# A change to a kernel

A Trainium2 kernel in raw Bass. Each change is traced through the code before it is run; then its result is given, and at the end why.

## The inputs

The reference program's inputs, by name, type and shape:

~~~text
L0_attn_x: float32 [1, 2048, 128]
L0_attn_Wq: float32 [128, 128]
L0_attn_bq: float32 [128]
L0_attn_Wk: float32 [128, 128]
L0_attn_bk: float32 [128]
L0_attn_Wv: float32 [128, 128]
L0_attn_bv: float32 [128]
L0_attn_Wo: float32 [128, 128]
L0_attn_bo: float32 [128]
L0_ffn_router_w: float32 [8, 128]
L0_ffn_expert_gate: float32 [8, 128, 256]
L0_ffn_expert_up: float32 [8, 128, 256]
L0_ffn_expert_down: float32 [8, 256, 128]
L0_ffn_shared_gate: float32 [128, 256]
L0_ffn_shared_up: float32 [128, 256]
L0_ffn_shared_down: float32 [256, 128]
~~~

## The kernel

This version passes the check below. Parts that the changes do not touch are left out, as marked.

~~~python
import struct
from contextlib import ExitStack
import concourse.bass as bass
# ... lines 4 to 9 stand in the diff
P = 128
BLK = 512
TPB = BLK // P
# ... lines 13 to 15 left out
PARTS = 3
LEAD = 8
BANKS = 3
PREPARE = ("x_in", "q_in", "k_in", "v_in")
# ... lines 20 to 24 left out
RING = 8
def make_plan(NB, G):
# ... lines 27 to 34 left out
    step_end, at = {}, 0
# ... lines 36 to 38 left out
    plan, job, pending = [], 0, []
# ... lines 40 to 65 left out
    for kind in PREPARE:
        put((kind, 0))
    unit = quad = 0
    before = 0
# ... lines 70 to 72 left out
        background = [(k, B + 1) for k in PREPARE if B + 1 < NB] + finish
# ... lines 74 to 97 left out
    put(("keep", G * B + G - 1))
    return plan, finish
def block_kernel(nc, x, Wq, bq, Wk, bk, Wv, bv, Wo, bo, router_w, w_gate, w_up, w_down,
                 s_gate, s_up, s_down, out):
    _, T, D = x.shape
    H, HD = 16, 8
    G = H // 4
    NB, NT = T // BLK, T // P
# ... lines 106 to 111 stand in the diff
    VC = HD + 1
    assert D == P and H * HD == D and STACK + PARTS <= KROWS
    plan, tail = make_plan(NB, G)
# ... lines 115 to 146 stand in the diff
        return [it for it in plan if it[0] == kind].index(item) + 1
    ctx = ExitStack()
    with ctx:
        def sb(name, shape, dt):
            return ctx.enter_context(nc.sbuf_tensor(name, shape, dt))
        def sem(name):
            return ctx.enter_context(nc.semaphore(name))
        ident = sb("ident", [P, P], F32)
        ident_bf = sb("ident_bf", [P, P], BF16)
        mask_qk = sb("mask_qk", [P, P], BF16)
        x_sb = sb("x_sb", [P, NT, D], F32)
        xT = sb("xT", [P, 2, BLK], F32)
        wT = sb("wT", [P, 4, D], F32)
        r_nat = sb("r_nat", [E, D], F32)
        rT = sb("rT", [P, E], F32)
        bias_qk = sb("bias_qk", [P, 2], F32)
        bias_vo = sb("bias_vo", [P, 2, D], F32)
        qk_f = sb("qk_f", [P, 2, 2, BLK], F32)
        qk_parts = sb("qk_parts", [P, 2, 2, PARTS, BLK], BF16)
        q_stack = sb("q_stack", [P, 2, H, BLK], BF16)
        k_stack = sb("k_stack", [P, NB, H, BLK], BF16)
# ... lines 168 to 171 left out
        max_parts = sb("max_parts", [P, 2, TPB, PARTS, 4], BF16)
        max_rows = sb("max_rows", [PARTS * 4, 2, BLK], BF16)
        oT = sb("oT", [P, 2, G, BLK], F32)
        w_nat = oT[:, 0, 0, :].rearrange("p (i d) -> p i d", i=4)
        denom_inv = sb("denom_inv", [P, H], F32)
        o_norm = sb("o_norm", [P, H, HD], F32)
        o_normT = sb("o_normT", [P, P], F32)
        y_res = sb("y_res", [P, D], F32)
        stats = sb("stats", [P, 6], F32)
# ... lines 181 to 191 stand in the diff
        best = sb("best", [P, TPB], F32)
# ... lines 193 to 205 stand in the diff
        def bank(it):
            if it == ("x_in", 0):
                return out_ps[:, :]
            if it == ("v_in", 0):
                return score_ps[:, 0, 0, :]
            return ring_ps[:, turn_of[it] % BANKS, :]
        x_loaded = [sem(f"x_loaded{b}") for b in range(NB)]
        proj_loaded = sem("proj_loaded")
        bias_loaded = sem("bias_loaded")
        moe_loaded = sem("moe_loaded")
# ... lines 216 to 218 left out
        consts_ready = sem("consts_ready")
# ... lines 220 to 246 left out
        values_done = sem("values_done")
# ... lines 248 to 254 left out
        y_made = sem("y_made")
        var1_ready = sem("var1_ready")
        rstd1_ready = sem("rstd1_ready")
        var2_ready = sem("var2_ready")
        rstd2_ready = sem("rstd2_ready")
        x1_turned = sem("x1_turned")
        x1T_kept = sem("x1T_kept")
        logits_read = sem("logits_read")
# ... lines 263 to 277 stand in the diff
        STACKED = 16
        CLEARED = 16
        units_before = {B: sum(1 for it in plan if it[0] == "probs" and it[2] < B) for B in range(NB + 1)}
        def last_quad(s):
            B, g = divmod(s, G)
            return next(it[1:] for it in plan if it[0] == "values" and it[2:] == (B, g, TPB * (B + 1) - 1))
        @block.sync
        def _(sp):
            for i, w in enumerate((Wq, Wk, Wv, Wo)):
                sp.dma_start(w_nat[:, i, :], w).then_inc(proj_loaded, 16)
            sp.dma_start(r_nat[:, :], router_w).then_inc(proj_loaded, 16)
# ... lines 289 to 295 left out
            def stack_q(b):
                sp.wait_ge(q_filled, min(b, 1) + 1)
                if b >= 2:
                    sp.wait_ge(exp_in_ready, units_before[b - 1])
                    sp.dma_start(q_stack[STACK:STACK + PARTS, b % 2, :, :],
                                 q_stack[STACK + PARTS:STACK + 2 * PARTS, b % 2, :, :]).then_inc(q_stacked[b], 16)
                sp.wait_ge(q_sent[b], 16)
                rows = parts_dram[0, b].rearrange("a (o d h) t -> o (a d) (h t)", o=1, d=HD)
                sp.dma_start(q_stack[0:STACK, b % 2, :, :],
                             rows.to_broadcast([PARTS, PARTS * HD, H * BLK])).then_inc(q_stacked[b], 16)
            def stack_k(b):
                sp.wait_ge(k_filled, b + 1)
                sp.wait_ge(k_sent[b], 16)
                for r in range(PARTS):
                    rows = parts_dram[1, b, r].rearrange("(o d h) t -> o d (h t)", o=1, d=HD)
                    sp.dma_start(k_stack[r * PARTS * HD:(r + 1) * PARTS * HD, b, :, :],
                                 rows.to_broadcast([PARTS, HD, H * BLK])).then_inc(k_stacked[b], 16)
            send(0, 0)
# ... lines 314 to 322 stand in the diff
            for it in plan:
                if it[0] == "v_in" and it[1] >= 1:
                    send(0, it[1])
# ... lines 326 to 328 left out
                elif it[0] == "maxrows":
                    s = it[1]
                    B, g = divmod(s, G)
# ... lines 332 to 342 stand in the diff
            pool.memset(mask_qk[:, :], 0.0).then_inc(pool_step, 1)
            pool.wait_ge(pool_step, 2)
            pool.affine_select(out=ident[:, :], in_=ident[:, :], compare_op=ALU.not_equal, fill=1.0,
                               base=0, pattern=[[-1, P]], channel_multiplier=1).then_inc(pool_step, 1)
            pool.wait_ge(pool_step, 3)
            pool.tensor_copy(ident_bf[:, :], ident[:, :]).then_inc(pool_step, 1)
            pool.affine_select(out=mask_qk[:, :], in_=mask_qk[:, :], compare_op=ALU.is_ge, fill=MASKED,
                               base=0, pattern=[[-1, P]], channel_multiplier=1).then_inc(pool_step, 1)
            pool.wait_ge(pool_step, 5)
            for b in range(NB):
                ones_pair = k_stack[64:96, b, :, :].bitcast(F32)
                pool.memset(ones_pair, ONES_PAIR).then_inc(k_filled, 1)
                pool.wait_ge(k_filled, b + 1)
                if b == 0:
                    pool.memset(v_aug[:, :, :], 1.0).then_inc(consts_ready, 1)
                    pool.wait_ge(consts_ready, 1)
                    pool.memset(q_stack[64:96, 1, :, :].bitcast(F32), 0.0).then_inc(q_filled, 1)
# ... lines 360 to 365 stand in the diff
            pool.wait_ge(pool_step, steps)
            pool.wait_ge(bias_loaded, 64)
            for it in plan:
                kind = it[0]
                if kind == "v_in":
                    b = it[1]
                    pool.wait_ge(x_turned, b + 1)
                    here = x_sb[:, TPB * b:TPB * b + TPB, :]
                    pool.tensor_tensor(here, here, bias_vo[:, 1:2, :].to_broadcast([P, TPB, D]),
                                       ALU.add).then_inc(bo_added, 1)
                elif kind == "probs":
                    _, n, B, g, j, i = it
                    if i == 3 and j >= TPB * B:
                        pool.wait_ge(probs_ready, n + 1)
                        first = (n - 3) % RING
                        square = probs[:, first:first + 4, 0:P]
                        pool.affine_select(out=square, in_=square, compare_op=ALU.is_ge, fill=0.0, base=0,
                                           pattern=[[0, 4], [1, P]], channel_multiplier=-1).then_inc(probs_masked, 1)
                elif kind == "out_proj":
                    T0 = it[1]
# ... lines 386 to 394 stand in the diff
            for i, bias in enumerate((bq, bk)):
                act.dma_start(bias_qk[:, i:i + 1], bias.rearrange("(h d) -> d h", d=HD),
                              allow_slow_non_contiguous=True).then_inc(bias_loaded, 16)
            for i, bias in enumerate((bv, bo)):
                act.dma_start(bias_vo[:, i, :], bias.rearrange("(a d) -> a d", a=1).to_broadcast([P, D])
                              ).then_inc(bias_loaded, 16)
            act.wait_ge(w_turned, 1)
            for i in range(2):
                act.activation(wT[:, i, :].rearrange("p (d h) -> p d h", d=HD),
                               score_ps[:, 1, 0, i * D:(i + 1) * D].rearrange("p (h d) -> p d h", d=HD), ACT.Copy).then_inc(w_kept, 1)
            act.activation(wT[:, 2:4, :], score_ps[:, 1, 0, 2 * D:4 * D].rearrange("p (i d) -> p i d", i=2), ACT.Copy).then_inc(w_kept, 1)
            act.wait_ge(w_turned, 2)
            act.activation(rT[:, :], score_ps[:, 1, 1, 0:E], ACT.Copy).then_inc(w_kept, 1)
            act.wait_ge(bias_loaded, 64)
            for it in plan:
# ... lines 410 to 420 left out
                elif kind == "probs":
# ... lines 422 to 426 left out
                    act.activation(probs[:, n % RING, 0:w], bank(it)[:, 0:w], ACT.Exp,
                                   scale=SCALE).then_inc(probs_ready, 1)
                elif kind == "maxrows":
# ... lines 430 to 433 left out
                    act.activation(max_rows[:, s % 2, :], bank(it)[0:4 * PARTS, :], ACT.Copy).then_inc(max_rows_kept, 1)
                elif kind == "keep":
                    s = it[1]
                    B, g = divmod(s, G)
                    act.wait_ge(values_done, upto("values", ("values", *last_quad(s))))
                    if B >= 2:
                        act.wait_ge(heads_turned, TPB * (B - 1))
                    act.activation(oT[:, B % 2, g, :], out_ps[:, :], ACT.Copy).then_inc(out_kept, 1)
                elif kind == "out_turn":
                    act.wait_ge(out_turned, it[1] + 1)
                    if it[1] >= 1:
                        act.wait_ge(out_projected, it[1])
                    act.activation(o_normT[:, :], bank(it)[:, 0:P], ACT.Copy).then_inc(out_turn_kept, 1)
                elif kind == "x_turn":
# ... lines 448 to 474 stand in the diff
            def link(ins):
                chain[0] += 1
                ins.then_inc(dve_step, 1)
                dve.wait_ge(dve_step, chain[0])
            def moments_of(which, t, src):
                link(dve.bn_stats(stats[:, :], src))
                link(dve.bn_aggr(moments[:, which, t, :], stats[:, :]))
                return dve.tensor_scalar(rstd[:, which, t:t + 1], moments[:, which, t, 1:2], LN_EPS, None, ALU.add)
            def normalised(which, t, dst, src):
                return dve.tensor_scalar(dst, src, moments[:, which, t, 0:1], rstd[:, which, t:t + 1],
                                         ALU.subtract, ALU.mult)
            dve.memset(q_stack[64:96, 0, :, :].bitcast(F32), 0.0).then_inc(q_filled, 1)
            dve.wait_ge(bias_loaded, 64)
            for it in plan:
# ... lines 489 to 521 left out
                elif kind == "negmax":
                    s = it[1]
                    B = s // G
# ... lines 525 to 560 left out
                elif kind == "route":
                    b = it[1]
                    dve.wait_ge(logits_ready, b + 1)
                    dve.tensor_copy(logits[:, :, :], bank(it)[:, 0:TPB * E].rearrange("p (t e) -> p t e", e=E)).then_inc(logits_read, 1)
                    dve.wait_ge(logits_read, b + 1)
                    if b >= 1:
                        dve.wait_ge(xs_ready, b)
                    dve.tensor_reduce(out=top[:, :], in_=logits[:, :, :], axis=AX.X, op=ALU.max).then_inc(top_ready, 1)
                    dve.wait_ge(top_ready, b + 1)
                    spread = lambda v: v.rearrange("p (t a) -> p t a", a=1).to_broadcast([P, TPB, E])
                    link(dve.tensor_tensor(rank[:, :, :], logits[:, :, :], spread(top[:, :]), ALU.is_equal))
                    if b == 0:
                        dve.wait_ge(consts_ready, 1 + E)
# ... lines 574 to 633 stand in the diff
            mm, turn = pe.matmul, pe.transpose
            pe.wait_ge(pool_step, 5)
            pe.wait_ge(proj_loaded, 16 * 5)
            for i in range(4):
                last = turn(score_ps[:, 1, 0, i * P:(i + 1) * P], w_nat[:, i, :], ident[:, :])
            last.then_inc(w_turned, 1)
            turn(score_ps[:, 1, 1, 0:E], r_nat[:, :], ident[0:E, 0:E]).then_inc(w_turned, 1)
            def wait_bank(it):
                u = turn_of[it] - BANKS
                if u < 0:
                    return
# ... lines 645 to 654 stand in the diff
                    b = it[1]
                    if b >= 1:
                        wait_bank(it)
                    pe.wait_ge(x_loaded[b], 16)
                    for t in range(TPB):
                        last = turn(bank(it)[:, t * P:(t + 1) * P], x_sb[:, TPB * b + t, :], ident[:, :])
                    last.then_inc(x_turned, 1)
                elif kind in ("q_in", "k_in"):
# ... lines 663 to 669 left out
                elif kind == "v_in":
# ... lines 671 to 673 left out
                    for t in range(TPB):
                        last = mm(bank(it)[:, t * P:(t + 1) * P], xT[:, b % 2, t * P:(t + 1) * P], wT[:, 2, :],
# ... lines 676 to 736 left out
                elif kind == "heads_turn":
# ... lines 738 to 741 left out
                    for g in range(G):
                        last = turn(bank(it)[:, g * P:(g + 1) * P], oT[:, B % 2, g, t * P:(t + 1) * P], ident[:, :])
# ... lines 744 to 748 left out
                elif kind == "out_proj":
                    wait_bank(it)
                    pe.wait_ge(out_turn_kept, it[1] + 1)
                    mm(bank(it)[:, 0:D], o_normT[:, :], wT[:, 3, :], start=True, stop=True).then_inc(out_projected, 1)
                elif kind == "x_turn":
# ... lines 754 to 756 left out
                    for t in range(TPB):
                        last = turn(bank(it)[:, t * P:(t + 1) * P], x_sb[:, TPB * b + t, :], ident[:, :])
                    last.then_inc(x1_turned, 1)
                elif kind == "route":
                    b = it[1]
                    wait_bank(it)
                    pe.wait_ge(x1T_kept, b + 1)
                    for t in range(TPB):
# ... lines 765 to 802 stand in the diff
_OUTS = [((1, 2048, 128), 'float32')]
def kernel(**inputs):
# ... lines 805 to 810 left out
    for name in _INS:
        a = _np.ascontiguousarray(inputs[name])
        arrays[f"in_{name}_dram"] = a
        args.append(nc.dram_tensor(f"in_{name}_dram", a.shape, _mybir.dt.from_np(a.dtype), kind="ExternalInput").ap())
    for i, (shape, dtype) in enumerate(_OUTS):
        dt = _mybir.dt.from_np(_np.dtype(dtype))
        args.append(nc.dram_tensor(f"out_{i}_dram", shape, dt, kind="ExternalOutput").ap())
# ... lines 818 to 821 left out
~~~

## The check

Each version is built for the chip and then run in the instruction-level simulator with its race detector on. The run must end, and the outputs must be finite and agree with the reference within bounds. A version can fail by a data race, a semaphore race, a deadlock, NaN or inf, wrong values, a read of memory that it has not written, or a refusal by the build. The simulator fills memory that was never written with NaN and refuses most reads of bytes that still belong to an earlier tile. The race detector takes semaphore waits and drains, with what follows from them, as order. Queue order serves between TensorE's matmuls and transposes, except in the row-tile case below; on another engine it does not order a compute instruction's write after an earlier compute instruction's read, whatever the distance. It also counts as data races, when nothing orders them, two engines on one PSUM bank and 32-partition quadrant, reads included; two matmuls from different row tiles of one tiling mode into one bank and quadrant; and two Pool instructions in which different Q7 cores both read or both write the same 16 partitions, the cores being counted from each operand's start partition. A wait on an engine's compute instruction covers its earlier compute instructions. Most reads of SBUF or PSUM bytes last written under another tensor's name are refused, padding included.

## Change 1, to the kernel above

~~~diff
--- before.py
+++ after.py
@@ -4,6 +4,8 @@
 from concourse import mybir
 F32 = mybir.dt.float32
 BF16 = mybir.dt.bfloat16
+F16 = mybir.dt.float16
+I32 = mybir.dt.int32
 ALU = mybir.AluOpType
 ACT = mybir.ActivationFunctionType
 AX = mybir.AxisListType
@@ -106,6 +108,7 @@
     E, _, FF = w_gate.shape
     FC = FF // P
     NE = E + 1
+    NX = (T + E * (P - 1)) // P
     SCALE = float(HD) ** -0.5
     STACK = PARTS * PARTS * HD
     KROWS = 96
@@ -115,32 +118,27 @@
     n_jobs = sum(1 for i in plan if i[0] == "scores")
     n_units = sum(1 for i in plan if i[0] == "probs")
     n_quads = sum(1 for i in plan if i[0] == "values")
-    route0 = [("x_turn", 0), ("route", 0), ("xs_turn", 0)]
-    first_q3 = [i for i, it in enumerate(plan) if it[0] == "values" and it[2] == NB - 1][NB * 4]
-    later = [i for i, it in enumerate(plan) if it[0] == "values" and i > first_q3]
-    for n, piece in enumerate(route0):
-        plan.insert(later[20 + 3 * n] + n, piece)
+    first = [i for i, it in enumerate(plan) if it[0] == "values" and it[2] == NB - 1]
+    for n, piece in enumerate((k, b) for b in range(NB - 1) for k in ("x_turn", "route")):
+        plan.insert(first[-14 + 2 * n] + n, piece)
+    shared = [(k, b, *f) for b in range(NB) for k, f in (("shared", (0,)), ("shared", (1,)), ("shared_out", ()))]
     moe = []
+    for piece in tail:
+        moe += [piece] + ([shared.pop(0)] if piece[0] != "norm1" and len(shared) > 5 else [])
+    for piece in (("x_turn", NB - 1), ("route", NB - 1), ("positions",), ("order",)):
+        moe += [piece] + [shared.pop(0)]
+        if piece[0] == "route":
+            moe += [shared.pop(0)]
+    assert len(shared) == 0, shared
+    for k in range(-3, NX + 1):
+        for kind, lag in (("sorted_in", 3), ("gate_up", 2), ("hid_turn", 0), ("expert_out", -1)):
+            if 0 <= k + lag < NX:
+                moe.append((kind, k + lag))
     for b in range(NB):
-        background = list(tail) if b == 0 else []
-        route = [("x_turn", b + 1), ("route", b + 1), ("xs_turn", b + 1)] if b + 1 < NB else []
-        for e in range(NE):
-            moe.append(("hidden", b, e))
-            if (b, e) != (0, 0):
-                moe.append(("down", *((b, e - 1) if e else (b - 1, NE - 1))))
-                if e == 0:
-                    moe.append(("moments2", b - 1))
-            if e == 1 and b:
-                moe.append(("norm2", b - 1))
-            for _ in range(2):
-                if background:
-                    moe.append(background.pop(0))
-            if e in (3, 5, 7) and route:
-                moe.append(route.pop(0))
-    moe += [("down", NB - 1, NE - 1), ("moments2", NB - 1), ("norm2", NB - 1)]
+        moe += [("moments2", b), ("norm2", b)]
     plan = plan + moe
     ring_kinds = ("probs", "q_in", "k_in", "x_in", "v_in", "maxrows", "heads_turn", "out_turn", "out_proj",
-                  "x_turn", "route", "xs_turn", "down")
+                  "x_turn", "route", "shared_out", "positions", "order", "sorted_in", "hid_turn", "expert_out")
     ring_items = [it for it in plan if it[0] in ring_kinds and it not in (("x_in", 0), ("v_in", 0))]
     turn_of = {it: n for n, it in enumerate(ring_items)}
     def upto(kind, item):
@@ -181,11 +179,9 @@
         moments = sb("moments", [P, 2, TPB, 2], F32)
         rstd = sb("rstd", [P, 2, TPB], F32)
         minus_half = sb("minus_half", [P, TPB], F32)
-        wg = sb("wg", [P, NE, FF], F32)
-        wu = sb("wu", [P, NE, FF], F32)
+        w_gu = sb("w_gu", [P, NE, 2 * FF], F32)
         wd = sb("wd", [P, NE, FC, D], F32)
         x1T = xT
-        xsT = qk_f[:, 0, :, :]
         xs = qk_f[:, 1, 0, :].rearrange("p (t d) -> p t d", t=TPB)
         logits = sb("logits", [P, TPB, E], F32)
         top = sb("top", [P, TPB], F32)
@@ -193,13 +189,41 @@
         rank = sb("rank", [P, TPB, E], F32)
         order = sb("order", [P, E], F32)
         score = sb("score", [P, TPB], F32)
-        half_hot = sb("half_hot", [P, 2, TPB, E], F32)
-        after = q_stack[:, :, :, :].rearrange("p a h t -> p (a h t)").bitcast(F32)
-        sig = after[:, 0:2 * BLK].rearrange("p (a n) -> p a n", a=2)
-        hid = after[:, 2 * BLK:6 * BLK].rearrange("p (a n) -> p a n", a=4)
-        acc = after[:, 6 * BLK:8 * BLK].rearrange("p (a t d) -> p a t d", a=2, t=TPB)
-        y_out = after[:, 8 * BLK:10 * BLK].rearrange("p (a t d) -> p a t d", a=2, t=TPB)
+        hot = sb("hot", [P, NT, E], BF16)
+        hot_before = sb("hot_before", [P, NT + 1, E], BF16)
+        after_q = q_stack[:, :, :, :].rearrange("p a h t -> p (a h t)").bitcast(F32)
+        after_k = k_stack[:, :, :, :].rearrange("p b h t -> p (b h t)").bitcast(F32)
+        def carve(region, shapes):
+            at, made = 0, []
+            for *shape, dt in shapes:
+                n = 1
+                for d in shape:
+                    n *= d
+                words = n // 2 if dt in (F16, BF16) else n
+                view = region[:, at:at + words]
+                view = view if dt == F32 else view.bitcast(dt)
+                names = "abc"[:len(shape)]
+                sizes = dict(zip(names, shape))
+                made.append(view.rearrange(f"p ({' '.join(names)}) -> p {' '.join(names)}", **sizes))
+                at += words
+            assert at <= region.shape[1]
+            return made
+        sig, hid = carve(after_q, [(2, BLK, F32), (4, BLK, F32)])
+        (xg, xgT, x_hid, x_hidT, x_out, yg, y_out, place_hot, tile_hot) = carve(after_k, [
+            (NX, D, F32), (4, P, F32), (4, FF, F32), (2, FF, F32), (4, D, F32), (NT, D, F32), (NT, D, F32),
+            (NT, P, F16), (NT, NX + 1, F16)])
+        (column, tile_no, full_tiles, lower, token) = carve(after_q[:, 6 * BLK:], [
+            (P, F32), (NX, F32), (NT, F32), (E, E, F32), (NT, F32)])
+        (counts, n_tiles, start, end, base, expert_f, slot_f, place_f, tile_f, expert_i, slot_i, place_i, tile_i,
+         source_i) = carve(after_q[:, 8 * BLK:], [
+            (E, F32), (E, F32), (E, F32), (E, F32), (E, F32), (NX, F32), (NT, F32), (NT, F32), (NT, F32), (NX, I32),
+            (NT, I32), (NT, I32), (NT, I32), (NX, I32)])
+        (earlier, ones_bf) = carve(after_q[:, 12 * BLK:], [(P, BF16), (P, BF16)])
+        (filled, summed, slots, before) = carve(after_q[:, 10 * BLK:], [
+            (E, NT, F32), (E, E, F32), (NT, E, F32), (NX, E, F32)])
         parts_dram = nc.dram_tensor("parts_dram", (2, NB, PARTS, P, BLK), BF16, kind="Internal").ap()
+        xs_dram = nc.dram_tensor("xs_dram", (T, D), F32, kind="Internal").ap()
+        sorted_dram = nc.dram_tensor("sorted_dram", (NX * P, D), F32, kind="Internal").ap()
         score_ps = ctx.enter_context(nc.psum_tensor("score_ps", [P, 2, 2, BLK], F32))
         ring_ps = ctx.enter_context(nc.psum_tensor("ring_ps", [P, BANKS, BLK], F32))
         out_ps = ctx.enter_context(nc.psum_tensor("out_ps", [P, BLK], F32))
@@ -263,15 +287,36 @@
         top_ready = sem("top_ready")
         score_tanh = sem("score_tanh")
         xs_ready = sem("xs_ready")
-        xs_turned = sem("xs_turned")
-        xsT_kept = sem("xsT_kept")
-        hidden_made = sem("hidden_made")
-        tanh_ready = sem("tanh_ready")
-        hidden_ready = sem("hidden_ready")
-        down_made = sem("down_made")
-        down_added = sem("down_added")
+        xs_stored = [sem(f"xs_stored{b}") for b in range(NB)]
+        hot_ready = sem("hot_ready")
+        hot_summed = sem("hot_summed")
+        mix_consts = sem("mix_consts")
+        shared_made = sem("shared_made")
+        shared_tanh = sem("shared_tanh")
+        shared_ready = sem("shared_ready")
+        shared_out_made = sem("shared_out_made")
+        shared_added = sem("shared_added")
+        positions_made = sem("positions_made")
+        positions_read = sem("positions_read")
+        places_ready = sem("places_ready")
+        experts_ready = sem("experts_ready")
+        order_made = sem("order_made")
+        order_ready = sem("order_ready")
+        gathered = [sem(f"gathered{k}") for k in range(NX)]
+        sorted_turned = sem("sorted_turned")
+        sorted_kept = sem("sorted_kept")
+        gate_up_made = sem("gate_up_made")
+        gate_tanh = sem("gate_tanh")
+        expert_hid_ready = sem("expert_hid_ready")
+        hid_turned = sem("hid_turned")
+        hid_kept = sem("hid_kept")
+        expert_out_made = sem("expert_out_made")
+        expert_out_kept = sem("expert_out_kept")
+        expert_out_stored = [sem(f"expert_out_stored{i}") for i in range(4)]
+        returned = [sem(f"returned{b}") for b in range(NB)]
+        y2_made = sem("y2_made")
         y_ready = sem("y_ready")
-        y_stored = [sem(f"y_stored{i}") for i in range(2)]
+        y_stored = sem("y_stored")
         block = ctx.enter_context(nc.Block())
         x_tiles = x.rearrange("a (n p) d -> p (a n) d", p=P)
         out_tiles = out.rearrange("a (n p) d -> p (a n) d", p=P)
@@ -314,9 +359,10 @@
             send(1, 0)
             stack_q(0)
             stack_k(0)
-            for w, s, dst in ((w_gate, s_gate, wg), (w_up, s_up, wu)):
-                sp.dma_start(dst[:, 0:E, :], w.rearrange("e d f -> d e f")).then_inc(moe_loaded, 16)
-                sp.dma_start(dst[:, E, :], s).then_inc(moe_loaded, 16)
+            for half, (w, s) in enumerate(((w_gate, s_gate), (w_up, s_up))):
+                columns = slice(half * FF, (half + 1) * FF)
+                sp.dma_start(w_gu[:, 0:E, columns], w.rearrange("e d f -> d e f")).then_inc(moe_loaded, 16)
+                sp.dma_start(w_gu[:, E, columns], s).then_inc(moe_loaded, 16)
             for e in range(E):
                 sp.dma_start(wd[:, e, :, :], w_down[e].rearrange("(c p) d -> p c d", p=P)).then_inc(moe_loaded, 16)
             sp.dma_start(wd[:, E, :, :], s_down.rearrange("(c p) d -> p c d", p=P)).then_inc(moe_loaded, 16)
@@ -332,11 +378,21 @@
                     sp.wait_ge(max_rows_kept, s + 1)
                     sp.dma_start(q_stack[STACK:STACK + PARTS, B % 2, 4 * g:4 * g + 4, :],
                                  max_rows[:, s % 2, :]).then_inc(max_rows_placed[s % 2], 16)
-            for b in range(NB):
-                sp.wait_ge(y_ready, b + 1)
-                sp.dma_start(out_tiles[:, TPB * b:TPB * b + TPB, :], y_out[:, b % 2]).then_inc(y_stored[b % 2], 16)
-            for i in range(2):
-                sp.wait_ge(y_stored[i], 16 * NB // 2)
+                elif it[0] == "route":
+                    b = it[1]
+                    sp.wait_ge(xs_ready, b + 1)
+                    sp.dma_start(xs_dram[b * BLK:(b + 1) * BLK, :].rearrange("(t p) d -> p t d", p=P),
+                                 xs[:, :, :]).then_inc(xs_stored[b], 16)
+                elif it[0] == "expert_out":
+                    k = it[1]
+                    sp.wait_ge(expert_out_kept, k + 1)
+                    sp.dma_start(sorted_dram[k * P:(k + 1) * P, :], x_out[:, k % 4, :]).then_inc(expert_out_stored[k % 4], 16)
+                elif it[0] == "norm2":
+                    b = it[1]
+                    sp.wait_ge(y_ready, b + 1)
+                    sp.dma_start(out_tiles[:, TPB * b:TPB * b + TPB, :],
+                                 y_out[:, TPB * b:TPB * b + TPB, :]).then_inc(y_stored, 16)
+            sp.wait_ge(y_stored, 16 * NB)
         @block.gpsimd
         def _(pool):
             pool.memset(ident[:, :], 0.0).then_inc(pool_step, 1)
@@ -360,6 +416,7 @@
                     pool.wait_ge(q_filled, 2)
             for e in range(E):
                 pool.memset(order[:, e:e + 1], float(E - e)).then_inc(consts_ready, 1)
+            pool.memset(hot_before[:, 0, :], 0.0).then_inc(consts_ready, 1)
             steps = 5
             pool.memset(minus_half[:, :], -0.5).then_inc(pool_step, 1)
             steps += 1
@@ -386,9 +443,59 @@
                     pool.wait_ge(var1_ready, T0 + 1)
                     pool.tensor_tensor(rstd[:, 0, T0 % TPB:T0 % TPB + 1], rstd[:, 0, T0 % TPB:T0 % TPB + 1],
                                        minus_half[:, 0:1], ALU.pow).then_inc(rstd1_ready, 1)
+                elif kind == "keep" and it[1] == NB * G - 1:
+                    pool.wait_ge(values_done, n_quads)
+                    pool.iota(column[:, :], [[1, P]], base=0, channel_multiplier=0,
+                              allow_small_or_imprecise_dtypes=True).then_inc(mix_consts, 1)
+                    pool.iota(tile_no[:, :], [[1, NX]], base=0, channel_multiplier=0,
+                              allow_small_or_imprecise_dtypes=True).then_inc(mix_consts, 1)
+                    pool.iota(full_tiles[:, :], [[P, NT]], base=0, channel_multiplier=0,
+                              allow_small_or_imprecise_dtypes=True).then_inc(mix_consts, 1)
+                    pool.iota(token[:, :], [[P, NT]], base=0, channel_multiplier=1,
+                              allow_small_or_imprecise_dtypes=True).then_inc(mix_consts, 1)
+                    pool.memset(lower[:, :, :], 1.0).then_inc(mix_consts, 1)
+                    pool.memset(ones_bf[:, :], 1.0).then_inc(mix_consts, 1)
+                    pool.wait_ge(mix_consts, 6)
+                    pool.affine_select(out=earlier[:, :], in_=ones_bf[:, :], compare_op=ALU.is_ge, fill=0.0, base=-1,
+                                       pattern=[[1, P]], channel_multiplier=-1).then_inc(mix_consts, 1)
+                    pool.affine_select(out=lower[:, :, :], in_=lower[:, :, :], compare_op=ALU.is_ge, fill=0.0,
+                                       base=-1, pattern=[[1, E], [-1, E]], channel_multiplier=0).then_inc(mix_consts, 1)
+                elif kind == "route":
+                    b = it[1]
+                    pool.wait_ge(hot_ready, b + 1)
+                    if b == 0:
+                        pool.wait_ge(consts_ready, 2 + E)
+                    for t in range(TPB * b, TPB * b + TPB):
+                        pool.tensor_tensor(hot_before[:, t + 1, :], hot_before[:, t, :], hot[:, t, :],
+                                           ALU.add).then_inc(hot_summed, 1)
+                        pool.wait_ge(hot_summed, t + 1)
+                elif kind == "order":
+                    pool.wait_ge(order_ready, 1)
+                    for b in range(NB):
+                        pool.wait_ge(xs_stored[b], 16)
+                    for k in range(NX):
+                        pool.indirect_dma_start(
+                            out=xg[:, k, :], out_offset=None, in_=xs_dram[:, :],
+                            in_offset=bass.IndirectOffsetOnAxis(ap=source_i[:, k:k + 1], axis=0),
+                            bounds_check=T - 1).then_inc(gathered[k], 16)
                 elif kind == "moments2":
-                    pool.wait_ge(var2_ready, it[1] + 1)
-                    pool.tensor_tensor(rstd[:, 1, :], rstd[:, 1, :], minus_half[:, :], ALU.pow).then_inc(rstd2_ready, 1)
+                    b = it[1]
+                    if b == 0:
+                        for i in range(4):
+                            pool.wait_ge(expert_out_stored[i], 16 * len(range(i, NX, 4)))
+                        for c in range(NB):
+                            for t in range(TPB * c, TPB * c + TPB):
+                                pool.indirect_dma_start(
+                                    out=yg[:, t, :], out_offset=None, in_=sorted_dram[:, :],
+                                    in_offset=bass.IndirectOffsetOnAxis(ap=slot_i[:, t:t + 1], axis=0),
+                                    bounds_check=NX * P - 1).then_inc(returned[c], 16)
+                            if c:
+                                pool.wait_ge(var2_ready, c)
+                                pool.tensor_tensor(rstd[:, 1, :], rstd[:, 1, :], minus_half[:, :],
+                                                   ALU.pow).then_inc(rstd2_ready, 1)
+                        pool.wait_ge(var2_ready, NB)
+                        pool.tensor_tensor(rstd[:, 1, :], rstd[:, 1, :], minus_half[:, :],
+                                           ALU.pow).then_inc(rstd2_ready, 1)
         @block.scalar
         def _(act):
             act.dma_start(x_sb[:, 0:TPB, :], x_tiles[:, 0:TPB, :]).then_inc(x_loaded[0], 16)
@@ -448,27 +555,45 @@
                     b = it[1]
                     act.wait_ge(x1_turned, b + 1)
                     if b >= 2:
-                        act.wait_ge(hidden_made, (b - 1) * NE * FC)
+                        act.wait_ge(shared_made, (b - 1) * FC)
                     act.activation(x1T[:, b % 2, :], bank(it), ACT.Copy).then_inc(x1T_kept, 1)
                 elif kind == "route":
                     b = it[1]
                     act.wait_ge(top_ready, b + 1)
                     act.activation(score[:, :], top[:, :], ACT.Tanh, scale=0.5).then_inc(score_tanh, 1)
-                elif kind == "xs_turn":
-                    b = it[1]
-                    act.wait_ge(xs_turned, b + 1)
-                    if b >= 2:
-                        act.wait_ge(hidden_made, (b - 1) * NE * FC)
-                    act.activation(xsT[:, b % 2, :], bank(it), ACT.Copy).then_inc(xsT_kept, 1)
-                elif kind == "hidden":
-                    _, b, e = it
-                    for f in range(FC):
-                        r = (b * NE + e) * FC + f
-                        act.wait_ge(hidden_made, r + 1)
-                        if r >= 2:
-                            act.wait_ge(hidden_ready, r - 1)
-                        act.activation(sig[:, r % 2, :], score_ps[:, r % 2, 0, :], ACT.Tanh,
-                                       scale=0.5).then_inc(tanh_ready, 1)
+                elif kind == "shared":
+                    _, b, f = it
+                    r = b * FC + f
+                    act.wait_ge(shared_made, r + 1)
+                    if r >= 2:
+                        act.wait_ge(shared_ready, r - 1)
+                    act.activation(sig[:, r % 2, :], score_ps[:, r % 2, 0, :], ACT.Tanh,
+                                   scale=0.5).then_inc(shared_tanh, 1)
+                elif kind == "sorted_in":
+                    k = it[1]
+                    act.wait_ge(sorted_turned, k + 1)
+                    if k >= 4:
+                        act.wait_ge(gate_up_made, k - 3)
+                    act.activation(xgT[:, k % 4, :], bank(it)[:, 0:P], ACT.Copy).then_inc(sorted_kept, 1)
+                elif kind == "gate_up":
+                    k = it[1]
+                    act.wait_ge(gate_up_made, k + 1)
+                    if k >= 4:
+                        act.wait_ge(hid_turned, k - 3)
+                    act.activation(x_hid[:, k % 4, :], score_ps[:, k % 4 // 2, k % 2, 0:FF], ACT.Tanh,
+                                   scale=0.5).then_inc(gate_tanh, 1)
+                elif kind == "hid_turn":
+                    k = it[1]
+                    act.wait_ge(hid_turned, k + 1)
+                    if k >= 2:
+                        act.wait_ge(expert_out_made, k - 1)
+                    act.activation(x_hidT[:, k % 2, :], bank(it)[:, 0:FF], ACT.Copy).then_inc(hid_kept, 1)
+                elif kind == "expert_out":
+                    k = it[1]
+                    act.wait_ge(expert_out_made, k + 1)
+                    if k >= 4:
+                        act.wait_ge(expert_out_stored[k % 4], 16 * (k // 4))
+                    act.activation(x_out[:, k % 4, :], bank(it)[:, 0:D], ACT.Copy, scale=0.5).then_inc(expert_out_kept, 1)
         @block.vector
         def _(dve):
             chain = [0]
@@ -574,60 +699,91 @@
                     link(dve.tensor_tensor(rank[:, :, :], rank[:, :, :],
                                            order[:, :].rearrange("p (a e) -> p a e", a=1).to_broadcast([P, TPB, E]), ALU.mult))
                     link(dve.tensor_reduce(out=best[:, :], in_=rank[:, :, :], axis=AX.X, op=ALU.max))
-                    link(dve.tensor_tensor(rank[:, :, :], rank[:, :, :], spread(best[:, :]), ALU.is_equal))
-                    if b >= 2:
-                        dve.wait_ge(down_added, (b - 1) * NE)
-                    link(dve.tensor_scalar(half_hot[:, b % 2, :, :], rank[:, :, :], 0.5, None, ALU.mult))
+                    dve.tensor_tensor(hot[:, TPB * b:TPB * b + TPB, :], rank[:, :, :], spread(best[:, :]),
+                                      ALU.is_equal).then_inc(hot_ready, 1)
                     dve.wait_ge(score_tanh, b + 1)
                     if b >= 1:
-                        dve.wait_ge(xs_turned, b)
+                        dve.wait_ge(xs_stored[b - 1], 16)
                     link(dve.tensor_scalar(score[:, :], score[:, :], 0.5, 0.5, ALU.mult, ALU.add))
                     for t in range(TPB):
                         last = dve.tensor_scalar(xs[:, t, :], x_sb[:, TPB * b + t, :], score[:, t:t + 1], None, ALU.mult)
                     last.then_inc(xs_ready, 1)
-                elif kind == "hidden":
-                    _, b, e = it
-                    for f in range(FC):
-                        r = (b * NE + e) * FC + f
-                        dve.wait_ge(tanh_ready, r + 1)
-                        link(dve.scalar_tensor_tensor(out=sig[:, r % 2, :], in0=sig[:, r % 2, :], scalar=1.0,
-                                                      in1=score_ps[:, r % 2, 0, :], op0=ALU.add, op1=ALU.mult))
-                        if r >= 2 * FC:
-                            dve.wait_ge(down_made, r // FC - 1)
-                        dve.tensor_tensor(hid[:, r % 4, :], sig[:, r % 2, :], score_ps[:, r % 2, 1, :],
-                                          ALU.mult).then_inc(hidden_ready, 1)
-                elif kind == "down":
-                    _, b, e = it
-                    n = b * NE + e
-                    dve.wait_ge(down_made, n + 1)
-                    if n >= 1:
-                        dve.wait_ge(down_added, n)
-                    if e < E:
-                        for t in range(TPB):
-                            so_far = x_sb[:, TPB * b + t, :] if e == 0 else acc[:, b % 2, t, :]
-                            last = dve.scalar_tensor_tensor(
-                                out=acc[:, b % 2, t, :], in0=bank(it)[:, t * P:(t + 1) * P],
-                                scalar=half_hot[:, b % 2, t, e:e + 1], in1=so_far, op0=ALU.mult, op1=ALU.add)
-                    else:
-                        last = dve.scalar_tensor_tensor(
-                            out=acc[:, b % 2, :, :].rearrange("p t d -> p (t d)"), in0=bank(it), scalar=0.5,
-                            in1=acc[:, b % 2, :, :].rearrange("p t d -> p (t d)"), op0=ALU.mult, op1=ALU.add)
-                    last.then_inc(down_added, 1)
+                elif kind == "shared":
+                    _, b, f = it
+                    r = b * FC + f
+                    dve.wait_ge(shared_tanh, r + 1)
+                    link(dve.scalar_tensor_tensor(out=sig[:, r % 2, :], in0=sig[:, r % 2, :], scalar=1.0,
+                                                  in1=score_ps[:, r % 2, 0, :], op0=ALU.add, op1=ALU.mult))
+                    if r >= 4:
+                        dve.wait_ge(shared_out_made, r // FC - 1)
+                    dve.tensor_tensor(hid[:, r % 4, :], sig[:, r % 2, :], score_ps[:, r % 2, 1, :],
+                                      ALU.mult).then_inc(shared_ready, 1)
+                elif kind == "shared_out":
+                    b = it[1]
+                    dve.wait_ge(shared_out_made, b + 1)
+                    so_far = x_sb[:, TPB * b:TPB * b + TPB, :].rearrange("p t d -> p (t d)")
+                    dve.scalar_tensor_tensor(out=so_far, in0=bank(it), scalar=0.5, in1=so_far,
+                                             op0=ALU.mult, op1=ALU.add).then_inc(shared_added, 1)
+                elif kind == "positions":
+                    dve.wait_ge(positions_made, 1)
+                    dve.wait_ge(mix_consts, 8)
+                    def over(v, n, inner):
+                        m = v.shape[1]
+                        if inner:
+                            return v.rearrange("p (m a) -> p m a", a=1).to_broadcast([P, m, n])
+                        return v.rearrange("p (a m) -> p a m", a=1).to_broadcast([P, n, m])
+                    pos = bank(it)[:, 0:NT * E].rearrange("p (t e) -> p t e", e=E)
+                    link(dve.tensor_copy(counts, bank(it)[:, NT * E:NT * E + E]))
+                    link(dve.tensor_tensor(filled, over(counts, NT, True), over(full_tiles, E, False), ALU.is_gt))
+                    link(dve.tensor_reduce(out=n_tiles, in_=filled, axis=AX.X, op=ALU.add))
+                    link(dve.tensor_tensor(summed, lower, over(n_tiles, E, False), ALU.mult))
+                    link(dve.tensor_reduce(out=start, in_=summed, axis=AX.X, op=ALU.add))
+                    link(dve.tensor_scalar(base, start, float(P), None, ALU.mult))
+                    dve.tensor_tensor(slots, pos, over(base, NT, False), ALU.add).then_inc(positions_read, 1)
+                    dve.wait_ge(positions_read, 1)
+                    link(dve.tensor_tensor(slots, slots, hot[:, :, :], ALU.mult))
+                    link(dve.tensor_reduce(out=slot_f, in_=slots, axis=AX.X, op=ALU.add))
+                    link(dve.tensor_copy(slot_i, slot_f))
+                    link(dve.tensor_scalar(place_i, slot_i, P - 1, None, ALU.bitwise_and))
+                    link(dve.tensor_scalar(tile_i, slot_i, P.bit_length() - 1, None, ALU.logical_shift_right))
+                    link(dve.tensor_copy(place_f, place_i))
+                    link(dve.tensor_copy(tile_f, tile_i))
+                    link(dve.tensor_tensor(tile_hot[:, :, 0:NX], over(tile_f, NX, True), over(tile_no, NT, False), ALU.is_equal))
+                    link(dve.tensor_tensor(tile_hot[:, :, 0:NX], tile_hot[:, :, 0:NX], over(token, NX, True), ALU.mult))
+                    dve.tensor_tensor(place_hot, over(place_f, P, True), over(column, NT, False),
+                                      ALU.is_equal).then_inc(places_ready, 1)
+                    link(dve.tensor_tensor(end, start, n_tiles, ALU.add))
+                    link(dve.tensor_tensor(before, over(tile_no, E, True), over(end, NX, False), ALU.is_ge))
+                    link(dve.tensor_reduce(out=expert_f, in_=before, axis=AX.X, op=ALU.add))
+                    dve.tensor_scalar(expert_i, expert_f, float(E - 1), None, ALU.min).then_inc(experts_ready, 1)
+                elif kind == "order":
+                    dve.wait_ge(order_made, 1)
+                    dve.tensor_copy(source_i, bank(it)[:, 0:NX]).then_inc(order_ready, 1)
+                elif kind == "gate_up":
+                    k = it[1]
+                    dve.wait_ge(gate_tanh, k + 1)
+                    both = score_ps[:, k % 4 // 2, k % 2, :]
+                    link(dve.scalar_tensor_tensor(out=x_hid[:, k % 4, :], in0=x_hid[:, k % 4, :], scalar=1.0,
+                                                  in1=both[:, 0:FF], op0=ALU.add, op1=ALU.mult))
+                    dve.tensor_tensor(x_hid[:, k % 4, :], x_hid[:, k % 4, :], both[:, FF:2 * FF],
+                                      ALU.mult).then_inc(expert_hid_ready, 1)
                 elif kind == "moments2":
                     b = it[1]
-                    dve.wait_ge(down_added, (b + 1) * NE)
+                    dve.wait_ge(returned[b], 16 * TPB)
+                    dve.wait_ge(shared_added, b + 1)
+                    here = x_sb[:, TPB * b:TPB * b + TPB, :]
+                    dve.tensor_tensor(here, here, yg[:, TPB * b:TPB * b + TPB, :], ALU.add).then_inc(y2_made, 1)
+                    dve.wait_ge(y2_made, b + 1)
                     for t in range(TPB):
-                        made = moments_of(1, t, acc[:, b % 2, t, :])
+                        made = moments_of(1, t, x_sb[:, TPB * b + t, :])
                         if t < TPB - 1:
                             link(made)
                     made.then_inc(var2_ready, 1)
                 elif kind == "norm2":
                     b = it[1]
                     dve.wait_ge(rstd2_ready, b + 1)
-                    if b >= 2:
-                        dve.wait_ge(y_stored[b % 2], 16 * (b // 2))
-                    for t in range(TPB):
-                        last = normalised(1, t, y_out[:, b % 2, t, :], acc[:, b % 2, t, :])
+                    for t in range(TPB * b, TPB * b + TPB):
+                        last = normalised(1, t % TPB, y_out[:, t, :], x_sb[:, t, :])
                     last.then_inc(y_ready, 1)
         @block.tensor
         def _(pe):
@@ -645,10 +801,10 @@
                 last = ring_items[u]
                 read = {"probs": probs_ready, "x_in": x_kept, "q_in": q_kept, "k_in": k_kept, "v_in": v_kept,
                         "maxrows": max_rows_kept, "heads_turn": heads_normed, "out_turn": out_turn_kept,
-                        "out_proj": y_made, "x_turn": x1T_kept, "route": logits_read, "xs_turn": xsT_kept,
-                        "down": down_added}[last[0]]
-                number = last[1] * NE + last[2] if last[0] == "down" else last[1]
-                pe.wait_ge(read, number + 1)
+                        "out_proj": y_made, "x_turn": x1T_kept, "route": logits_read,
+                        "shared_out": shared_added, "positions": positions_read, "order": order_ready,
+                        "sorted_in": sorted_kept, "hid_turn": hid_kept, "expert_out": expert_out_kept}[last[0]]
+                pe.wait_ge(read, (last[1] if len(last) > 1 else 0) + 1)
             for it in plan:
                 kind = it[0]
                 if kind == "x_in":
@@ -765,38 +921,75 @@
                         last = mm(bank(it)[:, t * E:(t + 1) * E], x1T[:, b % 2, t * P:(t + 1) * P], rT[:, :],
                                   start=True, stop=True)
                     last.then_inc(logits_ready, 1)
-                elif kind == "xs_turn":
-                    b = it[1]
-                    wait_bank(it)
-                    pe.wait_ge(xs_ready, b + 1)
-                    for t in range(TPB):
-                        last = turn(bank(it)[:, t * P:(t + 1) * P], xs[:, t, :], ident[:, :])
-                    last.then_inc(xs_turned, 1)
-                elif kind == "hidden":
-                    _, b, e = it
-                    if (b, e) == (0, 0):
+                elif kind == "shared":
+                    _, b, f = it
+                    r = b * FC + f
+                    if r == 0:
                         pe.wait_ge(moe_loaded, 16 * (4 + NE))
                         pe.wait_ge(scores_read, n_jobs)
-                    if e == 0:
-                        pe.wait_ge(xsT_kept, b + 1)
-                    tokens = x1T if e == E else xsT
-                    for f in range(FC):
-                        r = (b * NE + e) * FC + f
-                        if r >= 2:
-                            pe.wait_ge(hidden_ready, r - 1)
-                        mm(score_ps[:, r % 2, 0, :], wg[:, e, f * P:(f + 1) * P], tokens[:, b % 2, :], start=True, stop=True)
-                        mm(score_ps[:, r % 2, 1, :], wu[:, e, f * P:(f + 1) * P], tokens[:, b % 2, :],
-                           start=True, stop=True).then_inc(hidden_made, 1)
-                elif kind == "down":
-                    _, b, e = it
-                    n = b * NE + e
-                    pe.wait_ge(hidden_ready, FC * (n + 1))
-                    wait_bank(it)
+                    if r >= 2:
+                        pe.wait_ge(shared_ready, r - 1)
+                    pe.wait_ge(x1T_kept, b + 1)
+                    for half in range(2):
+                        at = half * FF + f * P
+                        last = mm(score_ps[:, r % 2, half, :], w_gu[:, E, at:at + P], x1T[:, b % 2, :], start=True, stop=True)
+                    last.then_inc(shared_made, 1)
+                elif kind == "shared_out":
+                    b = it[1]
+                    wait_bank(it)
+                    pe.wait_ge(shared_ready, FC * (b + 1))
                     for t in range(TPB):
                         for f in range(FC):
-                            last = mm(bank(it)[:, t * P:(t + 1) * P], hid[:, (FC * n + f) % 4, t * P:(t + 1) * P],
-                                      wd[:, e, f, :], start=f == 0, stop=f == FC - 1)
-                    last.then_inc(down_made, 1)
+                            last = mm(bank(it)[:, t * P:(t + 1) * P], hid[:, (FC * b + f) % 4, t * P:(t + 1) * P],
+                                      wd[:, E, f, :], start=f == 0, stop=f == FC - 1)
+                    last.then_inc(shared_out_made, 1)
+                elif kind == "positions":
+                    wait_bank(it)
+                    pe.wait_ge(hot_summed, NT)
+                    pe.wait_ge(mix_consts, 8)
+                    mm(bank(it)[:, 0:NT * E], earlier[:, :], hot[:, :, :].rearrange("p t e -> p (t e)"), start=True, stop=False)
+                    mm(bank(it)[:, 0:NT * E], ones_bf[:, :], hot_before[:, 0:NT, :].rearrange("p t e -> p (t e)"),
+                       start=False, stop=True)
+                    mm(bank(it)[:, NT * E:NT * E + E], ones_bf[:, :], hot_before[:, NT, :],
+                       start=True, stop=True).then_inc(positions_made, 1)
+                elif kind == "order":
+                    wait_bank(it)
+                    pe.wait_ge(places_ready, 1)
+                    for t in range(NT):
+                        last = mm(bank(it)[:, 0:NX], place_hot[:, t, :], tile_hot[:, t, 0:NX], start=t == 0, stop=t == NT - 1)
+                    last.then_inc(order_made, 1)
+                elif kind == "sorted_in":
+                    k = it[1]
+                    wait_bank(it)
+                    pe.wait_ge(gathered[k], 16)
+                    turn(bank(it)[:, 0:P], xg[:, k, :], ident[:, :]).then_inc(sorted_turned, 1)
+                elif kind == "gate_up":
+                    k = it[1]
+                    if k == 0:
+                        pe.wait_ge(experts_ready, 1)
+                        pe.wait_ge(shared_ready, NB * FC)
+                    if k >= 4:
+                        pe.wait_ge(expert_hid_ready, k - 3)
+                    pe.wait_ge(sorted_kept, k + 1)
+                    e = pe.value_load(expert_i[0:1, k:k + 1], min_val=0, max_val=E - 1)
+                    mm(score_ps[:, k % 4 // 2, k % 2, :], xgT[:, k % 4, :], w_gu[:, bass.ds(e, 1), :].rearrange("p a n -> p (a n)"),
+                       start=True, stop=True).then_inc(gate_up_made, 1)
+                elif kind == "hid_turn":
+                    k = it[1]
+                    wait_bank(it)
+                    pe.wait_ge(expert_hid_ready, k + 1)
+                    for f in range(FC):
+                        last = turn(bank(it)[:, f * P:(f + 1) * P], x_hid[:, k % 4, f * P:(f + 1) * P], ident[:, :])
+                    last.then_inc(hid_turned, 1)
+                elif kind == "expert_out":
+                    k = it[1]
+                    wait_bank(it)
+                    pe.wait_ge(hid_kept, k + 1)
+                    e = pe.value_load(expert_i[0:1, k:k + 1], min_val=0, max_val=E - 1)
+                    for f in range(FC):
+                        last = mm(bank(it)[:, 0:D], x_hidT[:, k % 2, f * P:(f + 1) * P],
+                                  wd[:, bass.ds(e, 1), f, :].rearrange("p a n -> p (a n)"), start=f == 0, stop=f == FC - 1)
+                    last.then_inc(expert_out_made, 1)
 _INS = ['L0_attn_x', 'L0_attn_Wq', 'L0_attn_bq', 'L0_attn_Wk', 'L0_attn_bk', 'L0_attn_Wv', 'L0_attn_bv',
         'L0_attn_Wo', 'L0_attn_bo', 'L0_ffn_router_w', 'L0_ffn_expert_gate', 'L0_ffn_expert_up',
         'L0_ffn_expert_down', 'L0_ffn_shared_gate', 'L0_ffn_shared_up', 'L0_ffn_shared_down']
~~~

### Trace

1. The hunks, in order.
   - Dtypes F16 and I32 are added.
   - `NX` is added.
   - The plan changes: `x_turn`/`route` for b in `range(NB - 1)` go among the last block's `values`. The list `moe` now holds tail, shared, positions, order, per-tile expert stages and the final norms. Ring kinds change with it.
   - SBUF: `w_gu` replaces `wg`/`wu`. `hot` and `hot_before` are new, and views are carved from `q_stack` and `k_stack`.
   - DRAM: `xs_dram` and `sorted_dram` are new.
   - Semaphores: the hidden/down family goes; shared, positions, order, gather, expert and return semaphores come.
   - SP: weight loads, `xs` stores, expert output stores, output stores.
   - Pool: `hot_before` memset, constants at the last `keep`, prefix sums at `route`, indirect gathers, pow steps.
   - ACT: the `x_turn` wait now names `shared_made`; shared, sorted_in, gate_up, hid_turn and expert_out are added.
   - DVE: one-hot, shared product, positions, order, gate_up, moments2, norm2.
   - PE: the `wait_bank` table and the matmuls of the new kinds.

2. Sizes. `_OUTS` gives T = 2048, so NB = 4 and NT = 16. The `gate_up` matmul writes 2·FF fp32 into one 512-column bank slice, and `hid` has four slots indexed with FC; FF = 256 and FC = 2 fit that. With E = 8, NX = (2048 + 1016)//128 = 23. `after_k` has 4·16·512/2 = 16384 words. Its carve takes 2944 + 512 + 1024 + 512 + 512 + 2048 + 2048 + 1024 + 192 = 10816, which fits. `after_q` has 8192 words; the pieces at 6, 8, 10 and 12 BLK take 247, about 205, 504 and 128 words, each below the next offset. Space closes.

3. `consts_ready` now totals 1 + E + 1, while DVE still waits for `1 + E`. Can the wrong increment meet that wait? All of them come from Pool, in the order `v_aug`, E `order` columns, `hot_before`; the (1+E)th belongs to the last `order` column. Pool's own wait for `2 + E` covers the memset of `hot_before[:, 0, :]`. Closed.

4. The constants in `after_q`: does Pool overwrite `q_stack` while scores matmuls still read it? At `("keep", 15)` it runs `pool.wait_ge(values_done, n_quads)`. The last `values` comes after every scores matmul on PE, and the Trainium skill (TensorE: Matmul & The Clock Gate) states that matmuls complete in program order. The reads are over. `lower` and `ones_bf` are read after `mix_consts` 6, and PE and DVE wait for 8. Closed.

5. The plan insertion. `pieces` for b = 0, 1, 2 are (x_turn,0), (route,0), (x_turn,1), (route,1), (x_turn,2), (route,2). They go at `first[-14]`, `[-12]`, `[-10]`, `[-8]`, `[-6]`, `[-4]`, each shifted by n. All six therefore stand before the last `values` of block 3, inside the old `plan`. `plan = plan + moe` then appends everything else. Items of kind `shared` exist only in `moe`. The spacing of block 2's `norm1` items is in lines left out and is not judged.

6. ACT at `x_turn`, by hand. The code is `act.wait_ge(x1_turned, b + 1)`; `if b >= 2: act.wait_ge(shared_made, (b - 1) * FC)`; then `act.activation(x1T[:, b % 2, :], ...).then_inc(x1T_kept, 1)`.
   - b = 0: no extra wait, slot 0, `x1T_kept` = 1.
   - b = 1: slot 1, `x1T_kept` = 2.
   - b = 2: slot 0 again, the wait is `shared_made >= 2`.
   - b = 3, in `moe`: the wait is `shared_made >= 4`.

7. Who can raise `shared_made` to 2 by then? The only increment is PE's `last.then_inc(shared_made, 1)` in kind `shared`, one per item. The first two items are ("shared", 0, 0) and ("shared", 0, 1), popped while `moe` is filled from `tail`. On PE's in-order stream they stand after (route, 2). The question is whether PE passes (route, 2) without ACT's third copy.

8. PE at (route, 2) runs `pe.wait_ge(x1T_kept, b + 1)`, so it needs `x1T_kept >= 3`. That semaphore is incremented only by ACT's `x_turn` activation, and its third increment stands behind `shared_made >= 2`. PE therefore stops at (route, 2), or earlier, with `shared_made` = 0; ACT stops at (x_turn, 2) with `x1T_kept` = 2. Each needs the other's later instruction. Neither wait depends on timing or data, so the cycle holds on every schedule. The Trainium skill (Debugging Trainium Hangs) names an unsatisfiable set of semaphore waits as a usual cause of a kernel hang.

9. Could the old plan have avoided it? There only block 0's route sat among the `values`, while `x_turn` 2 came during block 1's experts, after block 0's `hidden` items. The new order places three transposes over two `x1T` slots before any consumer. The assertion `len(shared) == 0` does not catch it: 12 items, 7 popped in the tail if it has that many non-`norm1` pieces, then 1 + 2 + 1 + 1 = 5.

10. Is anything met sooner than the stop? At `route`, DVE writes `xs` for b = 1 after `xs_stored[0]` reaches 16, so the store's read is done. SP stores after `xs_ready`. Pool's `hot_before` chain waits for `hot_summed` t + 1 after each add. `hot` for block b is ready at `hot_ready` b + 1 before Pool reads it. The `score` tile is rewritten by ACT after `top_ready` b + 1, and DVE's reduction for b waits for `xs_ready` b, which covers the earlier reads of `score`. These close.

11. Later regions, briefly. `y_stored` is only waited on at its full total of 64, and `returned[c]` at 64 for four gathers, so partial counts do not matter. `x_out` slots wait for their own store semaphore. `expert_i` is loaded by PE after `experts_ready`. DVE's integer steps work on exact small values. No legality objection appears in the printed lines.

12. Weighing. The cycle between ACT at (x_turn, 2) and PE at (route, 2) is certain, and no printed line breaks it. No race, unwritten read or build refusal was found ahead of it. The forecast is that the run stops in the last block's attention with these two engines waiting on each other.

Verdict before the run: it deadlocks (chance of passing: 3 in 100).

### Result

The version deadlocked.

~~~text
DeadlockException: Deadlock detected!
simulate(): machine quiescent with 41 timeline(s) still parked — deadlock:
  core 0 I-162: parked on SemWait { wait: SyncWait { sync_type: semaphore, id: 169, ant_name: Some("xs_ready"), wait_mode: sem_ge_imm, wait_value: Some(3), wait_reg: None }, receive_overhead_ns: 0 }
  core 0 I-2637: parked on SemWait { wait: SyncWait { sync_type: semaphore, id: 177, ant_name: Some("shared_made"), wait_mode: sem_ge_imm, wait_value: Some(2), wait_reg: None }, receive_overhead_ns: 8 }
  core 0 I-4195: parked on SemWait { wait: SyncWait { sync_type: semaphore, id: 147, ant_name: Some("logits_ready"), wait_mode: sem_ge_imm, wait_value: Some(3), wait_reg: None }, receive_overhead_ns: 7 }
  core 0 I-430: parked on SemWait { wait: SyncWait { sync_type: semaphore, id: 149, ant_name: Some("probs_ready"), wait_mode: sem_ge_imm, wait_value: Some(628), wait_reg: None }, receive_overhead_ns: 35 }
[cut]
~~~

## Trying a fix

Steps 6 to 8 found it. I-2637, parked on `shared_made` at 2, is ACT at `x_turn` 2; I-4195 is DVE on `logits_ready` 3, I-162 SP on `xs_ready` 3. The list is cut before PE. A repair needs `x1T` slots that hold all blocks: `qk_f[:, 0]`, freed from `xsT`, gives two.

~~~diff
--- before.py
+++ after.py
@@ -182,5 +182,6 @@
         w_gu = sb("w_gu", [P, NE, 2 * FF], F32)
         wd = sb("wd", [P, NE, FC, D], F32)
-        x1T = xT
+        x1T = [xT[:, 0, :], xT[:, 1, :], qk_f[:, 0, 0, :], qk_f[:, 0, 1, :]]
+        assert NB <= len(x1T)
         xs = qk_f[:, 1, 0, :].rearrange("p (t d) -> p t d", t=TPB)
         logits = sb("logits", [P, TPB, E], F32)
@@ -555,7 +556,5 @@
                     b = it[1]
                     act.wait_ge(x1_turned, b + 1)
-                    if b >= 2:
-                        act.wait_ge(shared_made, (b - 1) * FC)
-                    act.activation(x1T[:, b % 2, :], bank(it), ACT.Copy).then_inc(x1T_kept, 1)
+                    act.activation(x1T[b], bank(it), ACT.Copy).then_inc(x1T_kept, 1)
                 elif kind == "route":
                     b = it[1]
@@ -919,5 +918,5 @@
                     pe.wait_ge(x1T_kept, b + 1)
                     for t in range(TPB):
-                        last = mm(bank(it)[:, t * E:(t + 1) * E], x1T[:, b % 2, t * P:(t + 1) * P], rT[:, :],
+                        last = mm(bank(it)[:, t * E:(t + 1) * E], x1T[b][:, t * P:(t + 1) * P], rT[:, :],
                                   start=True, stop=True)
                     last.then_inc(logits_ready, 1)
@@ -933,5 +932,5 @@
                     for half in range(2):
                         at = half * FF + f * P
-                        last = mm(score_ps[:, r % 2, half, :], w_gu[:, E, at:at + P], x1T[:, b % 2, :], start=True, stop=True)
+                        last = mm(score_ps[:, r % 2, half, :], w_gu[:, E, at:at + P], x1T[b], start=True, stop=True)
                     last.then_inc(shared_made, 1)
                 elif kind == "shared_out":
~~~

Each block now has its own `x1T` slot, written once, so ACT needs no wait on `shared_made` and the cycle is gone. No space is added, and `xs` keeps `qk_f[:, 1, 0]`. The last attention reads of `qk_f` stand in left-out lines; they likely precede the normalised tiles that `x1_turned` 3 rests on. The larger risk is the expert path, gathers and register-indexed weights, which the stopped run never reached. Chance of passing: 77 in 100.

The patched version passed the check.

The run confirms the cure and that the later stages finish without a reported race; it was not run on a chip. No overlap or part of the change is given up, though `qk_f[:, 0]` stays occupied. "A repair needs `x1T` slots that hold all blocks" is false: three would do, block 3 waiting for block 0's `shared`. "ACT needs no wait on `shared_made`" holds only at `x_turn`. The last reads of `qk_f` were guessed.

## Why change 1 failed

The deciding rule comes from the code: on streams that each engine takes in plan order, a buffer-reuse wait must name an increment that the other engine reaches without the guarded write. Before the change, `x_turn` 2 stood behind block 0's `hidden` items, so the increments for its reuse wait came first. A chip would hang too; the Trainium skill on debugging hangs lists unsatisfiable semaphore waits as a cause (not run).

The trace in hindsight. The forecast was right. Steps 6 to 8 decided it. Step 9 is false in "over two `x1T` slots before any consumer": the `route` matmuls of blocks 0 and 1 also read those slots, and they come before x_turn 2; only the `shared` consumers come later. In step 2, E = 8 stands in the printed input shapes; FC = 2 follows from the two shared items per block, and NX = 23 rests on that E. Step 5 leaves unprinted spacing open. The first result settles the cycle but says nothing of the later stages in step 11; the patched version ran through them and passed.

To carry over. When a change moves a producer item earlier in a shared plan, check every buffer-reuse wait on it: the increment that it needs must come from an item that the other engine reaches without this producer's output.
